# Re-staggered attention/router pipeline (router logits moved to PSUM bank 7, loop unrolled by two), batched expert-index loads, and an FFN job pipeline one stage deeper

A Trainium2 kernel in raw Bass, reviewed for correctness before it was run.

## The reference

~~~python
import numpy as np
import jax
import jax.numpy as jnp
def _softmax(x, axis=-1):
    return jax.nn.softmax(x, axis=axis)
def _gelu(x):
    return jax.nn.gelu(x, approximate=True)
def _silu(x):
    return jax.nn.silu(x)
def _sigmoid(x):
    return jax.nn.sigmoid(x)
def _layernorm(x, axis=-1, eps=1e-05):
    m = jnp.mean(x, axis=axis, keepdims=True)
    v = jnp.var(x, axis=axis, keepdims=True)
    return (x - m) / jnp.sqrt(v + eps)
def _scatter_add(tgt, idx, src, axis=0):
    return tgt.at[idx].add(src)
def _segment_sum(src, seg, n):
    return jax.ops.segment_sum(src, seg, n)
kernel_name = 'mk_xattn_ffn_d1_seqx_r8_c1fb85'
def setup_inputs(seed: int=0):
    np.random.seed(seed)
    _w = jnp.asarray
    def _rec_inputs():
        import jax
        import jax.numpy as jnp
        _rk = jax.random.key(seed)
        x = 7.22e-05 + 1 * jax.random.normal(jax.random.fold_in(_rk, 1), (32, 64, 128), jnp.float32)
        _lenS = 64 - jax.random.randint(jax.random.fold_in(_rk, 7), (32,), 0, max(1, 64 // 4) + 1, jnp.int32)
        _lenS2 = 64 - jax.random.randint(jax.random.fold_in(_rk, 8), (32,), 0, max(1, 64 // 4) + 1, jnp.int32)
        _ctx_768P = jax.random.normal(jax.random.fold_in(_rk, 11), (32, 16, 96), jnp.float32)
        _ctx_768c = jax.random.dirichlet(jax.random.fold_in(_rk, 511), 0.3 * jnp.ones((16,), jnp.float32), (32, 64))
        _ctx_768t = jnp.einsum('bsk,bkd->bsd', _ctx_768c, _ctx_768P)
        _ctx_768t = _ctx_768t * jax.lax.rsqrt(jnp.mean(jnp.square(_ctx_768t)) + 1e-12) * 0.953939
        ctx_768 = -0.000191848 + 0.999787 * (_ctx_768t + 0.3 * jax.random.normal(jax.random.fold_in(_rk, 611), (32, 64, 96), jnp.float32))
        return (x, ctx_768)
    x, ctx_768 = _rec_inputs()
    def _L0_xattn_setup():
        import jax, jax.numpy as jnp
        import numpy as np
        Q_DIM = 128
        KV_DIM = 96
        HEADS = 16
        DK = Q_DIM // HEADS
        key = jax.random.key(seed)
        ks = jax.random.split(key, 6)
        B, T_q, T_kv = (4, 256, 256)
        s_q = 1.0 / np.sqrt(Q_DIM)
        s_kv = 1.0 / np.sqrt(KV_DIM)
        return {'q_tokens': jax.random.normal(ks[0], (B, T_q, Q_DIM), jnp.float32), 'kv_tokens': jax.random.normal(ks[1], (B, T_kv, KV_DIM), jnp.float32), 'Wq': jax.random.normal(ks[2], (Q_DIM, Q_DIM), jnp.float32) * s_q, 'Wk': jax.random.normal(ks[3], (Q_DIM, KV_DIM), jnp.float32) * s_kv, 'Wv': jax.random.normal(ks[4], (Q_DIM, KV_DIM), jnp.float32) * s_kv, 'Wo': jax.random.normal(ks[5], (Q_DIM, Q_DIM), jnp.float32) * s_q}
    _L0_xattn_all = _L0_xattn_setup()
    _L0_xattn_in = {k: v for k, v in _L0_xattn_all.items() if k in ('Wq', 'Wk', 'Wv', 'Wo')}
    del _L0_xattn_all
    def _L0_ffn_setup():
        import jax, jax.numpy as jnp
        import numpy as np
        B, S, D, E, F = (2, 256, 128, 8, 512)
        key = jax.random.key(seed)
        ks = jax.random.split(key, 4)
        return {'hidden_states': jax.random.normal(ks[0], (B, S, D), dtype=jnp.float32), 'Wr': jax.random.normal(ks[1], (D, E), dtype=jnp.float32) * (1.0 / np.sqrt(D)), 'W1': jax.random.normal(ks[2], (E, D, F), dtype=jnp.float32) * (1.0 / np.sqrt(D)), 'b1': jnp.zeros((E, F), dtype=jnp.float32), 'W2': jax.random.normal(ks[3], (E, F, D), dtype=jnp.float32) * (1.0 / np.sqrt(F)), 'b2': jnp.zeros((E, D), dtype=jnp.float32)}
    _L0_ffn_all = _L0_ffn_setup()
    _L0_ffn_in = {k: v for k, v in _L0_ffn_all.items() if k in ('Wr', 'W1', 'b1', 'W2', 'b2')}
    del _L0_ffn_all
    return {'x': x, 'ctx_768': ctx_768, 'L0_xattn_Wq': _L0_xattn_in['Wq'], 'L0_xattn_Wk': _L0_xattn_in['Wk'], 'L0_xattn_Wv': _L0_xattn_in['Wv'], 'L0_xattn_Wo': _L0_xattn_in['Wo'], 'L0_ffn_Wr': _L0_ffn_in['Wr'], 'L0_ffn_W1': _L0_ffn_in['W1'], 'L0_ffn_b1': _L0_ffn_in['b1'], 'L0_ffn_W2': _L0_ffn_in['W2'], 'L0_ffn_b2': _L0_ffn_in['b2']}
def reference(x, ctx_768, L0_xattn_Wq, L0_xattn_Wk, L0_xattn_Wv, L0_xattn_Wo, L0_ffn_Wr, L0_ffn_W1, L0_ffn_b1, L0_ffn_W2, L0_ffn_b2):
    import jax
    import jax.numpy as jnp
    def _L0_xattn_ref(q_tokens, kv_tokens, Wq, Wk, Wv, Wo):
        import jax, jax.numpy as jnp
        import numpy as np
        Q_DIM = 128
        KV_DIM = 96
        HEADS = 16
        DK = Q_DIM // HEADS
        B, T_q, _ = q_tokens.shape
        T_kv = kv_tokens.shape[1]
        q = q_tokens @ Wq.T
        k = kv_tokens @ Wk.T
        v = kv_tokens @ Wv.T
        q = q.reshape(B, T_q, HEADS, DK).transpose(0, 2, 1, 3)
        k = k.reshape(B, T_kv, HEADS, DK).transpose(0, 2, 1, 3)
        v = v.reshape(B, T_kv, HEADS, DK).transpose(0, 2, 1, 3)
        scale = 1.0 / jnp.sqrt(jnp.asarray(DK, q.dtype))
        attn = jnp.einsum('bhqd,bhkd->bhqk', q, k) * scale
        attn = jax.nn.softmax(attn, axis=-1)
        out = jnp.einsum('bhqk,bhkd->bhqd', attn, v)
        out = out.transpose(0, 2, 1, 3).reshape(B, T_q, Q_DIM)
        return out @ Wo.T
    def _L0_ffn_ref(hidden_states, Wr, W1, b1, W2, b2):
        import jax, jax.numpy as jnp
        import numpy as np
        B, S, D, E, F = (2, 256, 128, 8, 512)
        b, s, d = hidden_states.shape
        e = Wr.shape[1]
        x = hidden_states.reshape(b * s, d)
        router_logits = x @ Wr
        router_probs = jax.nn.softmax(router_logits, axis=-1)
        expert_idx = jnp.argmax(router_probs, axis=-1)
        p_max = jnp.max(router_probs, axis=-1, keepdims=True)
        def expert_mlp(w1, bb1, w2, bb2):
            h = jax.nn.gelu(x @ w1 + bb1, approximate=False)
            return h @ w2 + bb2
        outs = jax.vmap(expert_mlp)(W1, b1, W2, b2)
        onehot = jax.nn.one_hot(expert_idx, e, dtype=x.dtype)
        next_states = jnp.einsum('te,etd->td', onehot, outs)
        out = p_max * next_states
        return out.reshape(b, s, d)
    x = x + _L0_xattn_ref(_layernorm(x, axis=-1), ctx_768, L0_xattn_Wq, L0_xattn_Wk, L0_xattn_Wv, L0_xattn_Wo)
    x = x + _L0_ffn_ref(_layernorm(x, axis=-1), L0_ffn_Wr, L0_ffn_W1, L0_ffn_b1, L0_ffn_W2, L0_ffn_b2)
    return x
_drawn_inputs = setup_inputs
def setup_inputs(seed=0):
    import zlib
    import numpy as np
    out = dict(_drawn_inputs(seed))
    spreads = {'L0_ffn_b1': (0.0, 0.355), 'L0_ffn_b2': (0.0, 0.1)}
    factors = {}
    for name, (base, spread) in spreads.items():
        noise = np.random.default_rng([zlib.crc32(name.encode()), seed]).standard_normal(out[name].shape)
        drawn = base * np.exp(spread * noise) if base else spread * noise
        out[name] = jnp.asarray(drawn.astype(out[name].dtype))
    for name, factor in factors.items():
        out[name] = (out[name] * factor).astype(out[name].dtype)
    return out
~~~

## The kernel before

This version passed the check below.

Parts that the change does not touch are left out, as marked.

~~~python
import numpy as np
from contextlib import ExitStack
import concourse.bass as bass
from concourse import mybir
from concourse.alu_op_type import AluOpType as ALU
B, S, D = 32, 64, 128
KV = 96
H = 16
DK = D // H
E, F = 8, 512
P = 128
TOK = B * S
TILES = TOK // P
GROUPS = 4
GB = B // GROUPS
GT = TILES // GROUPS
GC = TOK // GROUPS
HP = H // 2
C = HP // 2
VC = 2 * DK + 2
FC = F // P
RW = D + 4
MEAN, VAR, RSTD, TOP = D, D + 1, D + 2, D + 3
SLOTS = TILES
CODES = E * SLOTS
JOBS = TILES + E - 1
JC = JOBS + 1
EARLY = TILES - 4
EPS = 1e-5
KV_PARTS = {"wk": D, "wv": D, "ctx_t": TOK}
CONST_PARTS = {"ident": P, "wq": D, "wo": D, "wr": E, "parity": 2, "first": E, "token1": TILES, "count_up": P, "partition": 1}
CONST16_PARTS = {"tri": P, "position": P, "code_row": CODES}
NOWHERE = 4095
def build(nc, a):
    f32, f16, i32, u32 = mybir.dt.float32, mybir.dt.float16, mybir.dt.int32, mybir.dt.uint32
    ACT, AX = mybir.ActivationFunctionType, mybir.AxisListType
    ds = bass.ds
    ctx = ExitStack()
    with ctx:
        def sb(name, shape, dt=f32):
            return ctx.enter_context(nc.sbuf_tensor(name, shape, dt))
        def sem(name):
            return ctx.enter_context(nc.semaphore(name))
# ... lines 44 to 87 left out
        xn2_t = sb("xn2_t", [D, P])
        top = sb("top", [P, 1])
        logit = sb("logit", [P, TILES, E])
        gexp = sb("gexp", [P, E])
        gsum = sb("gsum", [P, TILES])
# ... lines 93 to 97 left out
        rank = sb("rank", [P, TILES])
        rank_i = sb("rank_i", [P, TILES], i32)
        slot_i = sb("slot_i", [P, TILES], i32)
        pos = sb("pos", [P, TILES])
        code = sb("code", [P, TILES])
        where_pos = k_diag[:, 0, 0:TILES * P // 2].bitcast(f16).rearrange("p (t n) -> p t n", n=P)
        where_code = k_diag[:, 0, TILES * P // 2:TILES * P].bitcast(f16).rearrange("p (t n) -> p t n", n=CODES)
        cnt_i = sb("cnt_i", [P, 2, E], i32)
        ends = sb("ends", [P, E])
        past = sb("past", [P, JC, E])
        past_n = sb("past_n", [P, JC, E])
        job = sb("job", [P, 4, JC])
        job_i = sb("job_i", [P, JC], i32)
        pick = sb("pick", [CODES, JC])
        table = sb("table", [CODES, P])
        slots = sb("slots", [P, JC])
        empty = sb("empty", [P, JC])
        from_row = sb("from_row", [P, JC], i32)
        to_row = sb("to_row", [P, JC], i32)
        w1 = sb("w1", [D, E * F])
        w2 = sb("w2", [P, E * FC * D])
        b1 = sb("b1", [P, E * F])
        b2 = sb("b2", [P, E * D])
        NG, NR, NI = 6, 3, 3
        gathered = sb("gathered", [P, NG, RW])
        from_now = sb("from_now", [P, 2, NI], i32)
        to_now = sb("to_now", [P, 2, NI], i32)
        xf = sb("xf", [P, 2, D])
        xf_t = sb("xf_t", [D, 2, P])
# ... lines 127 to 130 left out
        bank = [ctx.enter_context(nc.psum_tensor(f"bank{i}", [P, 512], f32)) for i in range(8)]
        x_mid = nc.dram_tensor("x_mid", [TOK, RW], f32, kind="Internal").ap()
# ... lines 133 to 152 left out
        x2t_done, x2t_out, route_done, top_done, logit_done, gsum_done, row_done = (
            sem("x2t_done"), sem("x2t_out"), sem("route_done"), sem("top_done"),
            sem("logit_done"), sem("gsum_done"), sem("row_done"))
        row_kept, rows_out = sem("row_kept"), sem("rows_out")
        dve_met, pool_met = sem("dve_met"), sem("pool_met")
# ... lines 158 to 161 left out
        from_done, to_done = sem("from_done"), sem("to_done")
        got = [sem(f"got{k}") for k in range(NG)]
        put = [sem(f"put{k}") for k in range(NR)]
        xf_done, xft_done, xft_out, h_done, hid_done, ht_done, gelu_done, y_done, yb_done, res_done = (
            sem("xf_done"), sem("xft_done"), sem("xft_out"), sem("h_done"), sem("hid_done"),
            sem("ht_done"), sem("gelu_done"), sem("y_done"), sem("yb_done"), sem("res_done"))
        def after(eng, s, n):
            if not (isinstance(n, int) and n <= 0):
                eng.wait_ge(s, n)
        def pipeline(eng, iteration, steady, loop_end, end):
            for i in range(steady):
                iteration(i)
            with eng.Fori(steady, loop_end) as i:
                iteration(i)
            for i in range(loop_end, end):
                iteration(i)
        def valid(i, n):
            return not isinstance(i, int) or 0 <= i < n
        def has_job(q, n):
            return not isinstance(q, int) or 0 <= n < JOBS
        FIRST = NR + 2
        AHEAD = 4
        def all_jobs(eng, do_job, at_start):
            at_start(0, 0, FIRST)
            for n in range(FIRST):
                do_job(0, n)
            turns = (JOBS - FIRST - AHEAD) // NG
            with eng.Fori(0, turns) as q:
                at_start(q, FIRST, NG)
                for n in range(FIRST, FIRST + NG):
                    do_job(q, n)
            at_start(0, FIRST + turns * NG, JOBS - FIRST - turns * NG)
            for n in range(FIRST + turns * NG, JOBS):
                do_job(0, n)
        def at(i, n):
            return isinstance(i, int) and i == n
        LAG_XM, LAG_ROUTE, LAG_LOGIT, LAG_ROW = 3, 4, 5, 6
        PEEL, ATT_END = LAG_ROW, TILES + LAG_ROW
        def place_v(g, m, half, par):
            n = g * GB + m
            dst = v_diag[half * S:(half + 1) * S, n:n + GB - 1:2, :, par, half * DK:(half + 1) * DK]
            src = bank[3 + g % 2][m * S:(m + 1) * S, :].rearrange("p (t c m h d) -> p t c m h d", t=GT, m=2, h=2, d=DK)[:, :, :, half, par, :]
            return dst, src
        block = ctx.enter_context(nc.Block())
        @block.sync
        def _(sp):
# ... lines 208 to 228 left out
            with sp.Fori(0, TILES) as t:
                sp.wait_ge(row_kept, t + 1)
                sp.wait_ge(row_done, t + 1)
                sp.dma_start(mid[:, ds(t, 1), :], rows[:, ds(t, 1), :]).then_inc(rows_out, 16)
        @block.tensor
        def _(pe):
            mm = nc.tensor.matmul
            def project_q(g):
                pe.wait_ge(xt_out, g + 1)
                after(pe, q_out, g - 1)
                mm(bank[6 + g % 2][:, :], wq[:, :], q_t[:, g * GC:(g + 1) * GC], start=True, stop=True).then_inc(q_done, 1)
            k_banks = (0, 1, 2, 5)
            pe.wait_ge(ctx_in[0], 16)
            for g in range(GROUPS):
                if g == 1:
                    pe.wait_ge(ctx_in[1], 16)
                mm(bank[k_banks[g]][:, :], wk[:, :], ctx_t[:, g * GC:(g + 1) * GC], start=True, stop=True).then_inc(k_done, 1)
            for g in range(GROUPS):
                after(pe, v_out0, 4 * (g - 1))
# ... lines 248 to 267 left out
            def half_step(p, j):
                b = 2 * p + j
                if valid(b, B):
                    pe.wait_ge(q_par_done, b + 1)
                    after(pe, sub_done, b - 1)
                    mm(bank[j][:, :], q_par[:, j, :, :], k_diag[:, :, ds(b * S, S)], start=True, stop=True).then_inc(s_done, 1)
                if valid(b - 1, B):
                    pe.wait_ge(sub_done, b)
# ... lines 276 to 279 left out
                if valid(b - 2, B):
                    pe.wait_ge(exp_done, b - 1)
                    if j == 0:
                        after(pe, o_done, p - 1)
                    else:
                        pe.wait_ge(v_now_done, p)
                    for c in range(C):
                        for m in range(2):
                            n = 2 * c + m
                            last = mm(bank[4][j * S:(j + 1) * S, n * VC:(n + 1) * VC], p_t[:, j, n * S:(n + 1) * S],
                                      v_now[:, c, m, :] if j else v_diag[:, ds(b - 2, 1), c, m, :], start=True, stop=True)
                    last.then_inc(pv_done, 1)
            def iteration(p):
                if at(p, GT):
                    pe.wait_ge(k_diag_in[1], HP * 16)
                half_step(p, 0)
                if valid(p - 2, TILES):
                    pe.wait_ge(o_done, p - 1)
                    after(pe, ot_out, p - 2)
                    nc.tensor.transpose(bank[6][:, 0:P], o_sb[:, :], ident[:, :]).then_inc(ot_done, 1)
                if valid(p - LAG_ROUTE, TILES):
                    pe.wait_ge(xn2_done, p - LAG_ROUTE + 1)
                    after(pe, logit_done, p - LAG_ROUTE)
                    nc.tensor.transpose(bank[5][:, 0:P], xn2[:, :], ident[:, :]).then_inc(x2t_done, 1)
                half_step(p, 1)
                if valid(p - 2, TILES):
                    pe.wait_ge(ot_out, p - 1)
                    after(pe, xm_done, p - 2)
                    mm(bank[7][:, 0:D], o_t[:, :], wo[:, :], start=True, stop=True).then_inc(proj_done, 1)
                if valid(p - LAG_ROUTE, TILES):
                    pe.wait_ge(x2t_out, p - LAG_ROUTE + 1)
                    mm(bank[5][:, P:P + E], xn2_t[:, :], wr[:, :], start=True, stop=True).then_inc(route_done, 1)
                if at(p, TILES + 1):
                    count(0, EARLY)
                if at(p, TILES + 2):
                    mark(0, EARLY)
            def count(t0, t1):
                pe.wait_ge(onehot_done, 1 if t0 == 0 else 2)
                out = bank[0][:, 0:(TILES + 1) * E].rearrange("p (t e) -> p t e", e=E)
                last_t = TILES - 1
                mm(out[:, t0:t1, :], tri[:, :], onehot[:, t0:t1, :], start=t0 == 0, stop=False, skip_group_check=True)
                for t in range(t0, t1):
                    n = TILES - t
                    last = mm(out[:, t + 1:TILES + 1, :], ones[:, :], onehot[:, t:t + 1, :].to_broadcast([P, n, E]),
                              start=False, stop=t == last_t, skip_group_check=True)
                last.then_inc(rank_done, 1)
            def mark(t0, t1):
                pe.wait_ge(places_done, 1 if t0 == 0 else 2)
                for t in range(t0, t1):
                    last = mm(bank[1][0:CODES, 0:P], where_code[:, t, :], where_pos[:, t, :], start=t == 0, stop=t == TILES - 1)
                if t1 == TILES:
                    last.then_inc(table_done, 1)
            pipeline(pe, iteration, PEEL, TILES, ATT_END)
            count(EARLY, TILES)
            mark(EARLY, TILES)
            pe.wait_ge(table_out, 1)
            pe.wait_ge(jobs_done, 1)
            mm(bank[2][:, 0:JC], table[:, :], pick[:, :], start=True, stop=True).then_inc(slots_done, 1)
            pe.wait_ge(ffn_in, 4 * 16)
            pe.wait_ge(jobs_done, 1)
            pe.wait_ge(index_done, 1)
            def expert_of(j):
                return pe.value_load(job_i[0:1, ds(j, 1)], min_val=0, max_val=E - 1)
            def transpose_x(q, n):
                j, k = q * NG + n, n % 2
                pe.wait_ge(xf_done, j + 1)
                after(pe, xft_out, j - 1)
                nc.tensor.transpose(bank[6 + k][:, 0:P], xf[:, k, :], ident[:, :]).then_inc(xft_done, 1)
            def up(q, n):
                j, k = q * NG + n, n % 2
                pe.wait_ge(xft_out, j + 1)
                after(pe, hid_done, j - 1)
                mm(bank[k][:, :], xf_t[:, k, :], w1[:, ds(expert[n] * F, F)], start=True, stop=True).then_inc(h_done, 1)
            def transpose_h(q, n):
                j, k = q * NG + n, n % 2
                pe.wait_ge(hid_done, j + 1)
                after(pe, gelu_done, j - 1)
                for c in range(FC):
                    last = nc.tensor.transpose(bank[2 + k][:, c * P:(c + 1) * P], hid[:, k, c * P:(c + 1) * P], ident[:, :])
                last.then_inc(ht_done, 1)
            def down(q, n):
                j, k = q * NG + n, n % 2
                e = expert[n]
                pe.wait_ge(gelu_done, j + 1)
                after(pe, yb_done, j - 1)
                for c in range(FC):
                    last = mm(bank[4 + k][:, 0:D], hid_t[:, k, c * P:(c + 1) * P], w2[:, ds(e * (FC * D) + c * D, D)],
                              start=c == 0, stop=c == FC - 1)
                last.then_inc(y_done, 1)
            expert = {}
            def load_experts(q, n, count):
                for m in range(n - 1, n + count):
                    if has_job(q, m):
                        expert[m] = expert_of(q * NG + m)
            def do_job(q, n):
                up(q, n)
                if has_job(q, n - 1):
                    down(q, n - 1)
                if has_job(q, n + 2):
                    transpose_x(q, n + 2)
                transpose_h(q, n)
            transpose_x(0, 0)
            transpose_x(0, 1)
            all_jobs(pe, do_job, load_experts)
            down(0, JOBS - 1)
        @block.scalar
        def _(act):
            go = nc.scalar.activation
            act.wait_ge(zero_set, 1)
            go(k_diag[:, :, 0:GC], zero[:, 0:1].unsqueeze(2).to_broadcast([P, HP, GC]), ACT.Copy).then_inc(zeroed[0], 1)
            k_banks = (0, 1, 2, 5)
            for g in range(GROUPS):
                act.wait_ge(k_done, g + 1)
                go(k_t[:, g * GC:(g + 1) * GC], bank[k_banks[g]][:, :], ACT.Copy).then_inc(k_out, 1)
            for h in range(2):
                r = slice(h * S, (h + 1) * S)
                last = go(v_diag[r, :, :, :, (1 - h) * DK:(2 - h) * DK].rearrange("p b c m d -> p (b c m) d"),
                          zero[r, 0:1].unsqueeze(2).to_broadcast([S, B * C * 2, DK]), ACT.Copy)
            last.then_inc(v_fixed, 1)
            for g in range(GROUPS):
                act.wait_ge(v_done, g + 1)
                for half in range(2):
                    for par in range(2):
                        go(*place_v(g, 1, half, par), ACT.Copy).then_inc(v_out1, 1)
            def move_q(g):
                act.wait_ge(q_done, g + 1)
                go(q_t[:, g * GC:(g + 1) * GC], bank[6 + g % 2][:, :], ACT.Copy).then_inc(q_out, 1)
            for g in range(GROUPS):
                act.wait_ge(xt_done, g + 1)
                go(q_t[:, g * GC:(g + 1) * GC], bank[k_banks[g]][:, :], ACT.Copy).then_inc(xt_out, 1)
                if g:
                    move_q(g - 1)
            move_q(GROUPS - 1)
            def exps(b, j):
                act.wait_ge(st_done, b + 1)
                after(act, pv_done, b - 1)
                go(p_t[:, j, :], bank[2 + j][:, :], ACT.Exp, scale=float(DK) ** -0.5).then_inc(exp_done, 1)
            def iteration(p):
                if valid(2 * p - 1, B):
                    exps(2 * p - 1, 1)
                if valid(p - 2, TILES):
                    act.wait_ge(ot_done, p - 1)
                    after(act, proj_done, p - 2)
                    go(o_t[:, :], bank[6][:, 0:P], ACT.Copy).then_inc(ot_out, 1)
                if valid(2 * p, B):
                    exps(2 * p, 0)
                if valid(p - LAG_ROUTE, TILES):
                    act.wait_ge(x2t_done, p - LAG_ROUTE + 1)
                    after(act, route_done, p - LAG_ROUTE)
                    go(xn2_t[:, :], bank[5][:, 0:P], ACT.Copy).then_inc(x2t_out, 1)
                if valid(p - LAG_LOGIT, TILES):
                    t = p - LAG_LOGIT
                    after(act, gsum_done, t)
                    act.wait_ge(logit_done, t + 1)
                    go(gexp[:, :], logit[:, ds(t, 1), :].rearrange("p a e -> p (a e)"), ACT.Exp,
                       accum_out=gsum[:, ds(t, 1)]).then_inc(gsum_done, 1)
            pipeline(act, iteration, PEEL, TILES, ATT_END)
            def move_x(q, n):
                j, k = q * NG + n, n % 2
                act.wait_ge(xft_done, j + 1)
                after(act, h_done, j - 1)
                go(xf_t[:, k, :], bank[6 + k][:, 0:P], ACT.Copy).then_inc(xft_out, 1)
            def gelu(q, n):
                j, k = q * NG + n, n % 2
                act.wait_ge(ht_done, j + 1)
                after(act, y_done, j - 1)
                go(hid_t[:, k, :], bank[2 + k][:, :], ACT.Gelu).then_inc(gelu_done, 1)
            def do_job(q, n):
                if has_job(q, n + 2):
                    move_x(q, n + 2)
                gelu(q, n)
            act.wait_ge(table_done, 1)
            go(table[:, :], bank[1][0:CODES, 0:P], ACT.Copy).then_inc(table_out, 1)
            move_x(0, 0)
            move_x(0, 1)
            all_jobs(act, do_job, lambda q, n, count: None)
        @block.vector
        def _(dve):
            v = nc.vector
            v.memset(k_diag[:, :, GC:2 * GC], 0.0).then_inc(zeroed[1], 1)
            for half in range(2):
                dve.wait_ge(x_in[half], 16)
                for t in range(half * 2 * GT, (half + 1) * 2 * GT):
                    v.bn_stats(stats[:, t, :], rows[:, t, 0:D]).then_inc(stats_done, 1)
                dve.wait_ge(stats_done, (half + 1) * 2 * GT)
                for t in range(half * 2 * GT, (half + 1) * 2 * GT):
# ... lines 466 to 471 left out
            for half in range(2):
                dve.wait_ge(rstd1_done, half + 1)
                for t in range(half * 2 * GT, (half + 1) * 2 * GT):
                    v.tensor_scalar(xn[:, t, :], rows[:, t, 0:D], moments[:, t, 0:1], rstd1[:, t:t + 1],
                                    ALU.subtract, ALU.mult).then_inc(xn_done, 1)
                move_v(2 * half)
                move_v(2 * half + 1)
            weighted = bank[4][:, 0:2 * C * VC].rearrange("p (n w) -> p n w", w=VC)
            def largest(b, j):
                dve.wait_ge(s_done, b + 1)
                v.reduce_max(s_max[:, j, :], bank[j][:, :].rearrange("p (h k) -> p h k", h=HP), AX.X).then_inc(max_done, 1)
            def shift(b, j):
                dve.wait_ge(max_done, b + 1)
                after(dve, st_done, b - 1)
                v.tensor_tensor(s_sub[:, j, :].rearrange("p (h k) -> p h k", h=HP), bank[j][:, :].rearrange("p (h k) -> p h k", h=HP),
                                s_max[:, j, :].unsqueeze(2).to_broadcast([P, HP, S]), ALU.subtract).then_inc(sub_done, 1)
            def iteration(p):
                o, m, r, w = p - 2, p - LAG_XM, p - LAG_LOGIT, p - LAG_ROW
                if valid(o, TILES):
                    dve.wait_ge(pv_done, 2 * (o + 1))
                    v.reciprocal(den[:, :, :], weighted[:, :, 2 * DK:VC]).then_inc(den_done, 1)
                if valid(m, TILES):
                    dve.wait_ge(proj_done, m + 1)
                    after(dve, row_kept, m)
                    v.tensor_tensor(row[:, 0:D], bank[7][:, 0:D], rows[:, ds(m, 1), 0:D].rearrange("p a d -> p (a d)"), ALU.add).then_inc(xm_done, 1)
                if valid(o, TILES):
                    dve.wait_ge(den_done, o + 1)
                    after(dve, ot_done, o)
                    v.tensor_tensor(o_sb[:, :].rearrange("p (n m d) -> p n m d", n=2 * C, m=2),
                                    weighted[:, :, 0:2 * DK].rearrange("p n (m d) -> p n m d", m=2),
                                    den[:, :, :].unsqueeze(3).to_broadcast([P, 2 * C, 2, DK]), ALU.mult).then_inc(o_done, 1)
                if valid(r, TILES):
                    dve.wait_ge(route_done, r + 1)
                    v.reduce_max(top[:, :], bank[5][:, P:P + E], AX.X).then_inc(top_done, 1)
                if valid(2 * p, B):
                    largest(2 * p, 0)
                if valid(r, TILES):
                    dve.wait_ge(top_done, r + 1)
                    v.tensor_scalar(logit[:, ds(r, 1), :].rearrange("p a e -> p (a e)"), bank[5][:, P:P + E],
                                    top[:, :], None, ALU.subtract).then_inc(logit_done, 1)
                if at(p, TILES):
                    choose(0, EARLY)
                if valid(m, TILES):
                    dve.wait_ge(xm_done, m + 1)
                    v.bn_stats(stats2[:, :], row[:, 0:D]).then_inc(stats2_done, 1)
                if valid(2 * p, B):
                    shift(2 * p, 0)
                if valid(m, TILES):
                    dve.wait_ge(stats2_done, m + 1)
                    dve.sem_inc(dve_met, 1)
                    v.bn_aggr(row[:, MEAN:VAR + 1], stats2[:, :]).then_inc(moments2_done, 1)
                if valid(w, TILES):
                    dve.wait_ge(gsum_done, w + 1)
                    v.reciprocal(rows[:, ds(w, 1), TOP:RW].rearrange("p a d -> p (a d)"), gsum[:, ds(w, 1)]).then_inc(row_done, 1)
                if valid(2 * p + 1, B):
                    largest(2 * p + 1, 1)
                if valid(2 * p + 1, B):
                    shift(2 * p + 1, 1)
                if at(p, TILES + 1):
                    locate(0, EARLY)
                if at(p, TILES + 2):
                    place(0, EARLY)
            steps = [0]
            def then(ins):
                steps[0] += 1
                ins.then_inc(step, 1)
                dve.wait_ge(step, steps[0])
            def choose(t0, t1):
                n = t1 - t0
                dve.wait_ge(logit_done, t1)
                if t0 == 0:
                    dve.wait_ge(const_in, 16)
                    dve.wait_ge(const16_in, 16)
                t = slice(t0, t1)
                then(v.scalar_tensor_tensor(cand[:, t, :], logit[:, t, :], 0.0, first[:, :].unsqueeze(1).to_broadcast([P, n, E]),
                                            ALU.is_ge, ALU.mult))
                then(v.reduce_max(best[:, t], cand[:, t, :], AX.X))
                v.tensor_tensor(onehot[:, t, :], cand[:, t, :], best[:, t].unsqueeze(2).to_broadcast([P, n, E]), ALU.is_equal).then_inc(onehot_done, 1)
            def locate(t0, t1):
                n, t = t1 - t0, slice(t0, t1)
                dve.wait_ge(rank_done, 1 if t0 == 0 else 2)
                dve.wait_ge(onehot_done, 1 if t0 == 0 else 2)
                then(v.tensor_tensor(ranked[:, t, :], bank[0][:, t0 * E:t1 * E].rearrange("p (t e) -> p t e", e=E), onehot[:, t, :], ALU.mult))
                then(v.reduce_sum(rank[:, t], ranked[:, t, :], AX.X))
# ... lines 556 to 559 left out
            def place(t0, t1):
                for t in range(t0, t1):
                    v.tensor_scalar(where_pos[:, t, :], position[:, :], pos[:, t:t + 1], None, ALU.is_equal)
                    last = v.tensor_scalar(where_code[:, t, :], code_row[:, :], code[:, t:t + 1], token1[:, t:t + 1], ALU.is_equal, ALU.mult)
                last.then_inc(places_done, 1)
            pipeline(dve, iteration, PEEL, TILES, ATT_END)
            choose(EARLY, TILES)
            locate(EARLY, TILES)
            place(EARLY, TILES)
            then(v.tensor_single_scalar(cnt_i[:, 0, :], bank[0][:, TILES * E:(TILES + 1) * E], float(P - 1), ALU.add))
            then(v.tensor_single_scalar(cnt_i[:, 1, :], cnt_i[:, 0, :], 7, ALU.arith_shift_right))
            tiles_of = cnt_i[:, 1, :]
            then(v.tensor_tensor_scan(ends[:, :], tiles_of, tiles_of, 0.0, ALU.add, ALU.bypass))
            jobs = count_up[:, 0:JC]
            then(v.tensor_tensor(past[:, :, :], jobs.unsqueeze(2).to_broadcast([P, JC, E]),
                                 ends[:, :].unsqueeze(1).to_broadcast([P, JC, E]), ALU.is_ge))
            v.tensor_tensor(past_n[:, :, :], past[:, :, :], tiles_of.unsqueeze(1).to_broadcast([P, JC, E]), ALU.mult)
            then(v.reduce_sum(job[:, 0, :], past[:, :, :], AX.X))
            v.reduce_sum(job[:, 1, :], past_n[:, :, :], AX.X)
            then(v.scalar_tensor_tensor(job[:, 2, :], job[:, 0, :], float(SLOTS), jobs, ALU.mult, ALU.add))
            then(v.tensor_tensor(job[:, 3, :], job[:, 2, :], job[:, 1, :], ALU.subtract))
            v.tensor_single_scalar(job_i[:, :], job[:, 0, :], float(E - 1), ALU.min)
            v.tensor_scalar(pick[:, :], job[:, 3, :], partition[:, :], None, ALU.is_equal).then_inc(jobs_done, 1)
            dve.wait_ge(slots_done, 1)
            v.tensor_scalar(from_row[:, :], bank[2][:, 0:JC], -1.0, 0.0, ALU.add, ALU.max)
            then(v.tensor_scalar(empty[:, :], bank[2][:, 0:JC], 0.0, float(NOWHERE + 1), ALU.is_equal, ALU.mult))
            v.scalar_tensor_tensor(to_row[:, :], empty[:, :], -1.0, bank[2][:, 0:JC], ALU.add, ALU.add).then_inc(index_done, 1)
            def expert_of(j):
                return dve.value_load(job_i[0:1, ds(j, 1)], min_val=0, max_val=E - 1)
            def norm_x(q, n):
                j, k, g = q * NG + n, n % 2, n % NG
                dve.wait_ge(got[g], (q + n // NG + 1) * 16)
                after(dve, xft_done, j - 1)
                v.tensor_scalar(xf[:, k, :], gathered[:, g, 0:D], gathered[:, g, MEAN:MEAN + 1],
                                gathered[:, g, RSTD:RSTD + 1], ALU.subtract, ALU.mult).then_inc(xf_done, 1)
            def bias_h(q, n):
                j, k = q * NG + n, n % 2
                dve.wait_ge(h_done, j + 1)
                after(dve, ht_done, j - 1)
                v.tensor_tensor(hid[:, k, :], bank[k][:, :], b1[:, ds(expert[n] * F, F)], ALU.add).then_inc(hid_done, 1)
            def finish(q, n):
                j, k, g, r = q * NG + n, n % 2, n % NG, n % NR
                dve.wait_ge(y_done, j + 1)
                v.tensor_tensor(yb[:, k, :], bank[4 + k][:, 0:D], b2[:, ds(expert[n] * D, D)], ALU.add).then_inc(yb_done, 1)
                dve.wait_ge(yb_done, j + 1)
                after(dve, put[r], (q * (NG // NR) + n // NR) * 16)
                v.scalar_tensor_tensor(res[:, r, :], yb[:, k, :], gathered[:, g, TOP:RW], gathered[:, g, 0:D],
                                       ALU.mult, ALU.add).then_inc(res_done, 1)
            expert = {}
            def load_experts(q, n, count):
                for m in range(n - 1, n + count):
                    if has_job(q, m):
                        expert[m] = expert_of(q * NG + m)
            def do_job(q, n):
                bias_h(q, n)
                if has_job(q, n - 1):
                    finish(q, n - 1)
                if has_job(q, n + 3):
                    norm_x(q, n + 3)
            dve.wait_ge(ffn_in, 4 * 16)
            for n in range(3):
                norm_x(0, n)
            all_jobs(dve, do_job, load_experts)
            finish(0, JOBS - 1)
        @block.gpsimd
        def _(pool):
            g_ = nc.gpsimd
            n_filled = [0]
            def alone(ins):
                n_filled[0] += 1
                ins.then_inc(filled, 1)
                pool.wait_ge(filled, n_filled[0])
            g_.memset(zero[:, :], 0.0).then_inc(zero_set, 1)
# ... lines 633 to 653 left out
            def spread_q(b, j):
                after(pool, s_done, b - 1)
                pool.sem_inc(pool_met, 1)
                g_.tensor_tensor(q_par[:, j, :, :], q_t[:, ds(b * S, S)].unsqueeze(1).to_broadcast([P, 2, S]),
                                 parity[:, :].unsqueeze(2).to_broadcast([P, 2, S]), ALU.mult).then_inc(q_par_done, 1)
            def iteration(p):
                if valid(2 * p + 1, B):
                    spread_q(2 * p + 1, 1)
                if valid(2 * p - 1, B):
                    after(pool, pv_done, 2 * p - 2)
                    pool.sem_inc(pool_met, 1)
                    g_.tensor_copy(v_now[:, :, :, :], v_diag[:, ds(2 * p - 1, 1), :, :, :].rearrange("p a c m w -> p (a c) m w")).then_inc(v_now_done, 1)
                if valid(2 * p + 2, B):
                    spread_q(2 * p + 2, 0)
                if valid(p - LAG_XM, TILES):
# ... lines 669 to 672 left out
                    g_.tensor_tensor(row[:, RSTD:TOP], vare[:, :], neg_half[:, 0:1], ALU.pow).then_inc(rstd2_done, 1)
                    g_.tensor_tensor(xc[:, :], row[:, 0:D], row[:, MEAN:VAR].to_broadcast([P, D]), ALU.subtract).then_inc(rstd2_done, 1)
                    pool.wait_ge(rstd2_done, 2 * (t + 1))
                    after(pool, x2t_done, t)
                    g_.tensor_tensor(xn2[:, :], xc[:, :], row[:, RSTD:TOP].to_broadcast([P, D]), ALU.mult).then_inc(xn2_done, 1)
                    g_.tensor_copy(rows[:, ds(t, 1), 0:TOP].rearrange("p a d -> p (a d)"), row[:, 0:TOP]).then_inc(row_kept, 1)
            spread_q(0, 0)
            pipeline(pool, iteration, PEEL, TILES - 1, TILES + LAG_XM)
            pool.wait_ge(rows_out, TILES * 16)
            pool.wait_ge(index_done, 1)
            def copy_indices(q, n, now, row, s):
                g_.tensor_copy(now[:, n // NI % 2, :], row[:, ds(q * NG + n, NI)]).then_inc(s, 1)
                pool.wait_ge(s, q * (NG // NI) + n // NI + 1)
                pool.sem_inc(pool_met, 1)
            def gather(q, n):
                j, g = q * NG + n, n % NG
                if not (isinstance(q, int) and n < NG):
                    pool.wait_ge(res_done, j - NG + 1)
                    pool.sem_inc(pool_met, 1)
                if n % NI == 0:
                    copy_indices(q, n, from_now, from_row, from_done)
                g_.indirect_dma_start(out=gathered[:, g, :], out_offset=None, in_=x_mid,
                                      in_offset=bass.IndirectOffsetOnAxis(ap=from_now[:, n // NI % 2, n % NI:n % NI + 1].bitcast(u32), axis=0)).then_inc(got[g], 16)
            def scatter(q, n):
                j, r = q * NG + n, n % NR
                pool.wait_ge(res_done, j + 1)
                pool.sem_inc(pool_met, 1)
                if n % NI == 0:
                    copy_indices(q, n, to_now, to_row, to_done)
                g_.indirect_dma_start(out=a["out"], out_offset=bass.IndirectOffsetOnAxis(ap=to_now[:, n // NI % 2, n % NI:n % NI + 1].bitcast(u32), axis=0),
                                      in_=res[:, r, :], in_offset=None, bounds_check=TOK - 1, oob_is_err=False).then_inc(put[r], 16)
            def do_job(q, n):
                if has_job(q, n + AHEAD):
                    gather(q, n + AHEAD)
                if has_job(q, n - 2):
                    scatter(q, n - 2)
            for n in range(AHEAD):
                gather(0, n)
            all_jobs(pool, do_job, lambda q, n, count: None)
            scatter(0, JOBS - 2)
            scatter(0, JOBS - 1)
            for r in range(NR):
                pool.wait_ge(put[r], len(range(r, JOBS, NR)) * 16)
    return nc
_INS = ["x", "kv_in", "consts", "consts16", "w1", "b1", "w2", "b2"]
def kernel(x, ctx_768, L0_xattn_Wq, L0_xattn_Wk, L0_xattn_Wv, L0_xattn_Wo,
           L0_ffn_Wr, L0_ffn_W1, L0_ffn_b1, L0_ffn_W2, L0_ffn_b2):
    import concourse.bacc as bacc
    from concourse.bass_utils import run_bass_kernel_spmd
    c = np.ascontiguousarray
    data = {
# ... lines 724 to 727 left out
        "wo": c(np.asarray(L0_xattn_Wo).T.reshape(C, 2, 2, DK, D).transpose(0, 2, 1, 3, 4)).reshape(D, D),
        "wr": c(np.asarray(L0_ffn_Wr)),
        "w1": c(np.asarray(L0_ffn_W1).transpose(1, 0, 2)).reshape(D, E * F),
        "b1": c(np.asarray(L0_ffn_b1)).reshape(E * F),
# ... lines 732 to 747 left out
    for name in _INS:
        arrays[f"in_{name}"] = data[name]
        aps[name] = nc.dram_tensor(f"in_{name}", data[name].shape, mybir.dt.from_np(data[name].dtype), kind="ExternalInput").ap()
    aps["out"] = nc.dram_tensor("out_x", [TOK, D], mybir.dt.float32, kind="ExternalOutput").ap()
# ... lines 752 to 755 left out
~~~

## The change

The change hides latency in both phases. In attention, the transpose of the normalised row and the router matmul go into different iterations, the router logits move from bank 5 into the free columns of bank 7, and the hardware loop runs two iterations per turn. In the FFN, the hidden transpose trails `up` by one job and `down` trails it by two. The expert numbers of a whole turn are loaded together from `job_i`, which is laid out as four windows of eight.

~~~diff
--- before.py
+++ after.py
@@ -106,9 +106,9 @@
         ends = sb("ends", [P, E])
         past = sb("past", [P, JC, E])
         past_n = sb("past_n", [P, JC, E])
         job = sb("job", [P, 4, JC])
-        job_i = sb("job_i", [P, JC], i32)
+        job_i = sb("job_i", [P, 4 * 8], i32)
         pick = sb("pick", [CODES, JC])
         table = sb("table", [CODES, P])
         slots = sb("slots", [P, JC])
         empty = sb("empty", [P, JC])
@@ -170,11 +170,13 @@
                 eng.wait_ge(s, n)
         def pipeline(eng, iteration, steady, loop_end, end):
             for i in range(steady):
                 iteration(i)
-            with eng.Fori(steady, loop_end) as i:
-                iteration(i)
-            for i in range(loop_end, end):
+            turns = (loop_end - steady) // 2
+            with eng.Fori(0, turns) as i:
+                iteration(2 * i + steady)
+                iteration(2 * i + steady + 1)
+            for i in range(steady + 2 * turns, end):
                 iteration(i)
         def valid(i, n):
             return not isinstance(i, int) or 0 <= i < n
         def has_job(q, n):
@@ -192,11 +194,17 @@
                     do_job(q, n)
             at_start(0, FIRST + turns * NG, JOBS - FIRST - turns * NG)
             for n in range(FIRST + turns * NG, JOBS):
                 do_job(0, n)
+        def experts_of(engine, q, n):
+            turn, m0 = (0, 0) if n == 0 else ((n - FIRST) // NG + 1, n - 2)
+            _, e = nc.values_load_multi_w_load_instructions(
+                job_i[0:1, ds((q + turn) * (NG + 2), NG + 2)], engines=[engine], min_val=0, max_val=E - 1,
+                skip_runtime_bounds_check_because="they are counts, so not negative, and the minimum with E - 1 is taken")
+            return {m0 + i: e[i] for i in range(NG + 2)}
         def at(i, n):
             return isinstance(i, int) and i == n
-        LAG_XM, LAG_ROUTE, LAG_LOGIT, LAG_ROW = 3, 4, 5, 6
+        LAG_XM, LAG_X2T, LAG_ROUTE, LAG_ROW = 3, 4, 5, 6
         PEEL, ATT_END = LAG_ROW, TILES + LAG_ROW
         def place_v(g, m, half, par):
             n = g * GB + m
             dst = v_diag[half * S:(half + 1) * S, n:n + GB - 1:2, :, par, half * DK:(half + 1) * DK]
@@ -297,19 +305,21 @@
                     pe.wait_ge(o_done, p - 1)
                     after(pe, ot_out, p - 2)
                     nc.tensor.transpose(bank[6][:, 0:P], o_sb[:, :], ident[:, :]).then_inc(ot_done, 1)
                 if valid(p - LAG_ROUTE, TILES):
-                    pe.wait_ge(xn2_done, p - LAG_ROUTE + 1)
-                    after(pe, logit_done, p - LAG_ROUTE)
+                    pe.wait_ge(x2t_out, p - LAG_ROUTE + 1)
+                    pe.wait_ge(xm_done, min(p - 2, TILES) if isinstance(p, int) else p - 2)
+                    mm(bank[7][:, P:P + E], xn2_t[:, :], wr[:, :], start=True, stop=True).then_inc(route_done, 1)
+                if valid(p - LAG_X2T, TILES):
+                    pe.wait_ge(xn2_done, p - LAG_X2T + 1)
+                    after(pe, x2t_out, p - LAG_X2T)
                     nc.tensor.transpose(bank[5][:, 0:P], xn2[:, :], ident[:, :]).then_inc(x2t_done, 1)
                 half_step(p, 1)
                 if valid(p - 2, TILES):
                     pe.wait_ge(ot_out, p - 1)
                     after(pe, xm_done, p - 2)
+                    after(pe, logit_done, p - LAG_ROUTE + 1)
                     mm(bank[7][:, 0:D], o_t[:, :], wo[:, :], start=True, stop=True).then_inc(proj_done, 1)
-                if valid(p - LAG_ROUTE, TILES):
-                    pe.wait_ge(x2t_out, p - LAG_ROUTE + 1)
-                    mm(bank[5][:, P:P + E], xn2_t[:, :], wr[:, :], start=True, stop=True).then_inc(route_done, 1)
                 if at(p, TILES + 1):
                     count(0, EARLY)
                 if at(p, TILES + 2):
                     mark(0, EARLY)
@@ -337,10 +347,8 @@
             mm(bank[2][:, 0:JC], table[:, :], pick[:, :], start=True, stop=True).then_inc(slots_done, 1)
             pe.wait_ge(ffn_in, 4 * 16)
             pe.wait_ge(jobs_done, 1)
             pe.wait_ge(index_done, 1)
-            def expert_of(j):
-                return pe.value_load(job_i[0:1, ds(j, 1)], min_val=0, max_val=E - 1)
             def transpose_x(q, n):
                 j, k = q * NG + n, n % 2
                 pe.wait_ge(xf_done, j + 1)
                 after(pe, xft_out, j - 1)
@@ -367,21 +375,21 @@
                               start=c == 0, stop=c == FC - 1)
                 last.then_inc(y_done, 1)
             expert = {}
             def load_experts(q, n, count):
-                for m in range(n - 1, n + count):
-                    if has_job(q, m):
-                        expert[m] = expert_of(q * NG + m)
+                expert.update(experts_of(mybir.EngineType.PE, q, n))
             def do_job(q, n):
                 up(q, n)
+                if has_job(q, n + 1):
+                    transpose_x(q, n + 1)
                 if has_job(q, n - 1):
-                    down(q, n - 1)
-                if has_job(q, n + 2):
-                    transpose_x(q, n + 2)
-                transpose_h(q, n)
+                    transpose_h(q, n - 1)
+                if has_job(q, n - 2):
+                    down(q, n - 2)
             transpose_x(0, 0)
-            transpose_x(0, 1)
             all_jobs(pe, do_job, load_experts)
+            transpose_h(0, JOBS - 1)
+            down(0, JOBS - 2)
             down(0, JOBS - 1)
         @block.scalar
         def _(act):
             go = nc.scalar.activation
@@ -422,14 +430,14 @@
                     after(act, proj_done, p - 2)
                     go(o_t[:, :], bank[6][:, 0:P], ACT.Copy).then_inc(ot_out, 1)
                 if valid(2 * p, B):
                     exps(2 * p, 0)
+                if valid(p - LAG_X2T, TILES):
+                    act.wait_ge(x2t_done, p - LAG_X2T + 1)
+                    after(act, route_done, p - LAG_X2T)
+                    go(xn2_t[:, :], bank[5][:, 0:P], ACT.Copy).then_inc(x2t_out, 1)
                 if valid(p - LAG_ROUTE, TILES):
-                    act.wait_ge(x2t_done, p - LAG_ROUTE + 1)
-                    after(act, route_done, p - LAG_ROUTE)
-                    go(xn2_t[:, :], bank[5][:, 0:P], ACT.Copy).then_inc(x2t_out, 1)
-                if valid(p - LAG_LOGIT, TILES):
-                    t = p - LAG_LOGIT
+                    t = p - LAG_ROUTE
                     after(act, gsum_done, t)
                     act.wait_ge(logit_done, t + 1)
                     go(gexp[:, :], logit[:, ds(t, 1), :].rearrange("p a e -> p (a e)"), ACT.Exp,
                        accum_out=gsum[:, ds(t, 1)]).then_inc(gsum_done, 1)
@@ -444,16 +452,17 @@
                 act.wait_ge(ht_done, j + 1)
                 after(act, y_done, j - 1)
                 go(hid_t[:, k, :], bank[2 + k][:, :], ACT.Gelu).then_inc(gelu_done, 1)
             def do_job(q, n):
-                if has_job(q, n + 2):
-                    move_x(q, n + 2)
-                gelu(q, n)
+                if has_job(q, n + 1):
+                    move_x(q, n + 1)
+                if has_job(q, n - 1):
+                    gelu(q, n - 1)
             act.wait_ge(table_done, 1)
             go(table[:, :], bank[1][0:CODES, 0:P], ACT.Copy).then_inc(table_out, 1)
             move_x(0, 0)
-            move_x(0, 1)
             all_jobs(act, do_job, lambda q, n, count: None)
+            gelu(0, JOBS - 1)
         @block.vector
         def _(dve):
             v = nc.vector
             v.memset(k_diag[:, :, GC:2 * GC], 0.0).then_inc(zeroed[1], 1)
@@ -485,9 +494,9 @@
                 after(dve, st_done, b - 1)
                 v.tensor_tensor(s_sub[:, j, :].rearrange("p (h k) -> p h k", h=HP), bank[j][:, :].rearrange("p (h k) -> p h k", h=HP),
                                 s_max[:, j, :].unsqueeze(2).to_broadcast([P, HP, S]), ALU.subtract).then_inc(sub_done, 1)
             def iteration(p):
-                o, m, r, w = p - 2, p - LAG_XM, p - LAG_LOGIT, p - LAG_ROW
+                o, m, r, w = p - 2, p - LAG_XM, p - LAG_ROUTE, p - LAG_ROW
                 if valid(o, TILES):
                     dve.wait_ge(pv_done, 2 * (o + 1))
                     v.reciprocal(den[:, :, :], weighted[:, :, 2 * DK:VC]).then_inc(den_done, 1)
                 if valid(m, TILES):
@@ -499,19 +508,10 @@
                     after(dve, ot_done, o)
                     v.tensor_tensor(o_sb[:, :].rearrange("p (n m d) -> p n m d", n=2 * C, m=2),
                                     weighted[:, :, 0:2 * DK].rearrange("p n (m d) -> p n m d", m=2),
                                     den[:, :, :].unsqueeze(3).to_broadcast([P, 2 * C, 2, DK]), ALU.mult).then_inc(o_done, 1)
-                if valid(r, TILES):
-                    dve.wait_ge(route_done, r + 1)
-                    v.reduce_max(top[:, :], bank[5][:, P:P + E], AX.X).then_inc(top_done, 1)
                 if valid(2 * p, B):
                     largest(2 * p, 0)
-                if valid(r, TILES):
-                    dve.wait_ge(top_done, r + 1)
-                    v.tensor_scalar(logit[:, ds(r, 1), :].rearrange("p a e -> p (a e)"), bank[5][:, P:P + E],
-                                    top[:, :], None, ALU.subtract).then_inc(logit_done, 1)
-                if at(p, TILES):
-                    choose(0, EARLY)
                 if valid(m, TILES):
                     dve.wait_ge(xm_done, m + 1)
                     v.bn_stats(stats2[:, :], row[:, 0:D]).then_inc(stats2_done, 1)
                 if valid(2 * p, B):
@@ -522,10 +522,19 @@
                     v.bn_aggr(row[:, MEAN:VAR + 1], stats2[:, :]).then_inc(moments2_done, 1)
                 if valid(w, TILES):
                     dve.wait_ge(gsum_done, w + 1)
                     v.reciprocal(rows[:, ds(w, 1), TOP:RW].rearrange("p a d -> p (a d)"), gsum[:, ds(w, 1)]).then_inc(row_done, 1)
+                if valid(r, TILES):
+                    dve.wait_ge(route_done, r + 1)
+                    v.reduce_max(top[:, :], bank[7][:, P:P + E], AX.X).then_inc(top_done, 1)
                 if valid(2 * p + 1, B):
                     largest(2 * p + 1, 1)
+                if valid(r, TILES):
+                    dve.wait_ge(top_done, r + 1)
+                    v.tensor_scalar(logit[:, ds(r, 1), :].rearrange("p a e -> p (a e)"), bank[7][:, P:P + E],
+                                    top[:, :], None, ALU.subtract).then_inc(logit_done, 1)
+                if at(p, TILES):
+                    choose(0, EARLY)
                 if valid(2 * p + 1, B):
                     shift(2 * p + 1, 1)
                 if at(p, TILES + 1):
                     locate(0, EARLY)
@@ -577,16 +586,16 @@
             then(v.reduce_sum(job[:, 0, :], past[:, :, :], AX.X))
             v.reduce_sum(job[:, 1, :], past_n[:, :, :], AX.X)
             then(v.scalar_tensor_tensor(job[:, 2, :], job[:, 0, :], float(SLOTS), jobs, ALU.mult, ALU.add))
             then(v.tensor_tensor(job[:, 3, :], job[:, 2, :], job[:, 1, :], ALU.subtract))
-            v.tensor_single_scalar(job_i[:, :], job[:, 0, :], float(E - 1), ALU.min)
+            for turn in range(4):
+                j0 = 0 if turn == 0 else FIRST - 2 + (turn - 1) * NG
+                v.tensor_single_scalar(job_i[:, turn * (NG + 2):(turn + 1) * (NG + 2)], job[:, 0, j0:j0 + NG + 2], float(E - 1), ALU.min)
             v.tensor_scalar(pick[:, :], job[:, 3, :], partition[:, :], None, ALU.is_equal).then_inc(jobs_done, 1)
             dve.wait_ge(slots_done, 1)
             v.tensor_scalar(from_row[:, :], bank[2][:, 0:JC], -1.0, 0.0, ALU.add, ALU.max)
             then(v.tensor_scalar(empty[:, :], bank[2][:, 0:JC], 0.0, float(NOWHERE + 1), ALU.is_equal, ALU.mult))
             v.scalar_tensor_tensor(to_row[:, :], empty[:, :], -1.0, bank[2][:, 0:JC], ALU.add, ALU.add).then_inc(index_done, 1)
-            def expert_of(j):
-                return dve.value_load(job_i[0:1, ds(j, 1)], min_val=0, max_val=E - 1)
             def norm_x(q, n):
                 j, k, g = q * NG + n, n % 2, n % NG
                 dve.wait_ge(got[g], (q + n // NG + 1) * 16)
                 after(dve, xft_done, j - 1)
@@ -606,21 +615,20 @@
                 v.scalar_tensor_tensor(res[:, r, :], yb[:, k, :], gathered[:, g, TOP:RW], gathered[:, g, 0:D],
                                        ALU.mult, ALU.add).then_inc(res_done, 1)
             expert = {}
             def load_experts(q, n, count):
-                for m in range(n - 1, n + count):
-                    if has_job(q, m):
-                        expert[m] = expert_of(q * NG + m)
+                expert.update(experts_of(mybir.EngineType.DVE, q, n))
             def do_job(q, n):
                 bias_h(q, n)
-                if has_job(q, n - 1):
-                    finish(q, n - 1)
-                if has_job(q, n + 3):
-                    norm_x(q, n + 3)
+                if has_job(q, n + 2):
+                    norm_x(q, n + 2)
+                if has_job(q, n - 2):
+                    finish(q, n - 2)
             dve.wait_ge(ffn_in, 4 * 16)
-            for n in range(3):
+            for n in range(2):
                 norm_x(0, n)
             all_jobs(dve, do_job, load_experts)
+            finish(0, JOBS - 2)
             finish(0, JOBS - 1)
         @block.gpsimd
         def _(pool):
             g_ = nc.gpsimd
@@ -703,15 +711,15 @@
                                       in_=res[:, r, :], in_offset=None, bounds_check=TOK - 1, oob_is_err=False).then_inc(put[r], 16)
             def do_job(q, n):
                 if has_job(q, n + AHEAD):
                     gather(q, n + AHEAD)
-                if has_job(q, n - 2):
-                    scatter(q, n - 2)
+                if has_job(q, n - 3):
+                    scatter(q, n - 3)
             for n in range(AHEAD):
                 gather(0, n)
             all_jobs(pool, do_job, lambda q, n, count: None)
-            scatter(0, JOBS - 2)
-            scatter(0, JOBS - 1)
+            for n in range(JOBS - 3, JOBS):
+                scatter(0, n)
             for r in range(NR):
                 pool.wait_ge(put[r], len(range(r, JOBS, NR)) * 16)
     return nc
 _INS = ["x", "kv_in", "consts", "consts16", "w1", "b1", "w2", "b2"]
~~~

## The check

The check is the build for the chip, then a run in the instruction-level simulator with its race detector on. The run must end, and the outputs must be finite and agree with the reference within bounds. The ways it can end:

A. it passes
B. a data race: two accesses to the same memory (SBUF, PSUM or DRAM) that nothing orders, a PSUM bank conflict among them
C. a semaphore race: a wait that different increments can meet, or an increment or clear that is not ordered with a wait and can change what the wait sees
D. deadlock or hang: instructions wait on each other for ever, whether the build finds the cycle, the simulator stops, or the run times out
E. NaN or inf turns up in an output or on the way
F. wrong values: finite, but they differ from the reference by more than the check allows
G. a read of memory that was never written or still holds another tile's data, or an access out of bounds
H. the build refuses the kernel: no space, an operand or instruction that the hardware rules do not allow, or a check of the builder such as low-precision accumulation
I. the chip stops the program with an error

## The review, before the run

Constants: TILES = 16, JOBS = 23, JC = 24, FIRST = 5, NG = 6, two FFN loop turns, PEEL = 6, ATT_END = 22.

**Loop split.** PE, ACT and DVE run 6..15 in five double turns, then 16..21. Pool has loop_end 15, so four double turns cover 6..13 and 14..18 are unrolled. No iteration is lost or repeated, and every `valid` that is taken as true inside the loops holds there.

**Expert windows.** The windows start at jobs 0, 3, 9 and 15, eight wide, so the last ends at 23 ≤ 24. `experts_of` gives keys 0..7, 3..10 (job q*6+key) and 15..22. `up(n)`, `down(n-2)`, `bias_h` and `finish` stay inside these. PE waits for `jobs_done`, and DVE waits for `slots_done`, which follows it. The loader's signature cannot be checked from the text.

**FFN.**
- `up` overwrites bank k only after `hid_done` ≥ j-1.
- `transpose_h(n-1)` waits for `gelu_done` ≥ j-2, and `down(n-2)` waits for `yb_done` ≥ j-3. Each count matches the previous user of that bank.
- `gather(m)` waits for `res_done` ≥ m-5. `finish(m-6)` now follows `norm_x(m-2)` on DVE, so the old `from_now` indices have been consumed.
- `finish(m)` needs `scatter(m-3)`, which needs only earlier results, so there is no cycle. The `to_done` counts reach 8 at job 21, as the waits ask. All tails drain.

**Bank 5.** PE writes it and ACT reads it. `after(pe, x2t_out, p - LAG_X2T)` guards reuse. `xn2_t` is guarded by `after(act, route_done, p - LAG_X2T)`.

**Bank 7, steady state.** PE writes the projection to columns 0:128 and the logits to 128:136. DVE reads both. The PSUM page of the Trainium skill says to guard by bank and quadrant, because accesses to disjoint columns of one bank still collide.
- The route matmul for p-5 waits for `xm_done` ≥ p-2, so the last projection has been read.
- The projection then waits for `after(pe, logit_done, p - LAG_ROUTE + 1)`, so route p-5 has been read.
- DVE reaches that logit after `largest(2p+1,1)`, which needs only `half_step(p,1)`, issued before the projection. There is no cycle.

**Bank 7, tail.** The only `logit_done` wait left on PE sits under `if valid(p - 2, TILES)`. That branch ends at p = 17, but routes continue at p = 18, 19 and 20.
- p = 18, route 13: the projection at p = 17 waited for `logit_done` ≥ 13, so logits 0..12 are read. Safe.
- p = 19, route 14: PE ran `mark(0, EARLY)` at p = 18, which waits for `places_done`. DVE increments that after logit 13 in its iteration 18. Safe, by accident.
- p = 20, route 15: the waits are `x2t_out` ≥ 16 and `xm_done` ≥ 16. The second was met long before.
  - `x2t_out` 16 comes from ACT iteration 19, which required `x2t_done` ≥ 16 and `route_done` ≥ 15. Both are PE increments.
  - ACT waits for logit 14 only in the `gsum` step after that copy. Its preceding `gsum` covers only logit 13.
  - `half_step`, `count` and `mark` contribute nothing at p = 19 or 20. The `xn2_done` ≥ 16 wait goes back to DVE's moments of iteration 18.

So PE may write `bank[7][:, P:P + E]` for tile 15 while DVE still runs `reduce_max(top...)` or the `logit` subtraction for tile 14 on the same words. Both chains start at route 14: DVE does two small reads, while PE and ACT do one transpose and one copy. The usual timing may keep the values right, but no semaphore orders the pair. The old code waited for `logit_done` on every transpose and so covered the tail.

The place least to be trusted is the route branch at p = 20.

Chances: A 0.12, B 0.76, C 0.02, D 0.02, E 0.01, F 0.02, G 0.01, H 0.04, I 0.00.

Forecast: B

## The result

The version failed with a data race.

~~~text
PsumBankConflict: PSUM bank conflict (core 0): PE WRITE(bank7) and the earlier DVE READ(bank7) both use PSUM bank 7, partitions 0-31, and nothing orders them: the earlier instruction is DVE instruction #286 and engine PE is only synchronized with DVE instructions through #283. Two engines may not access one 2048-byte PSUM bank within the same 32-partition quadrant at the same time, reads included and whether or not their bytes overlap (here partitions 0-127 on DVE and 0-127 on PE): the bank is one single-ported RAM per partition and the hardware does not arbitrate. On trn2 the NEFF runs to completion and NRT reports TRAINIUM_NC_ERROR_TYPE_PSUM_COLLISION (NRT_EXEC_COMPLETED_WITH_ERR, code 1004), a colliding read can return corrupted data and a colliding Activation or DVE write is mostly dropped; measured for every pairing of a PE write, an Activation read or write and a DVE read or write in one block, clean across quadrants and across banks. Order the two with a semaphore wait, or put them on different banks. (neuron-cc's scheduler fences such pairs, in a pass concourse does not run; Tile serializes the accesses to each PSUM bank.)
Prior Instruction I-2406 : DVE TensorScalarPtr wait:S[top_done]>=15 out=[dt.float32@logit_set+112:[[128, 128], [1, 8]]] in=[dt.float32@bank7_set+128:[[512, 128], [1, 8]], dt.float32@top_set:[[1, 128], [1, 1]]] op0=AluOpType.subtract reverse0=False op1=AluOpType.bypass reverse1=False apply_transpose=False is_tensor_scalar_addr=False is_scalar_tensor_tensor=False is_tensor_tensor_scan=False negate_second_output=False  update:S[logit_done]++1
Current Instruction I-759 :  PE Matmult wait:S[xm_done]>=16 out=[dt.float32@bank7_set+128:[[512, 128], [1, 8]]] in=[dt.float32@consts_set+384:[[547, 128], [1, 8]], dt.float32@xn2_t_set:[[128, 128], [1, 128]]] start_tensor_calc=True stop_tensor_calc=True tile_size=(128, 128) tile_position=(0, 0)  update:S[route_done]++1
~~~

## The repair

A later version passed the same check. Against the failing version:

~~~diff
--- before.py
+++ after.py
@@ -301,29 +301,31 @@
                 if at(p, GT):
                     pe.wait_ge(k_diag_in[1], HP * 16)
                 half_step(p, 0)
                 if valid(p - 2, TILES):
                     pe.wait_ge(o_done, p - 1)
                     after(pe, ot_out, p - 2)
                     nc.tensor.transpose(bank[6][:, 0:P], o_sb[:, :], ident[:, :]).then_inc(ot_done, 1)
                 if valid(p - LAG_ROUTE, TILES):
                     pe.wait_ge(x2t_out, p - LAG_ROUTE + 1)
-                    pe.wait_ge(xm_done, min(p - 2, TILES) if isinstance(p, int) else p - 2)
+                    if not (isinstance(p, int) and p - 2 > TILES):
+                        pe.wait_ge(xm_done, p - 2)
+                    after(pe, logit_done, p - LAG_ROUTE)
                     mm(bank[7][:, P:P + E], xn2_t[:, :], wr[:, :], start=True, stop=True).then_inc(route_done, 1)
                 if valid(p - LAG_X2T, TILES):
                     pe.wait_ge(xn2_done, p - LAG_X2T + 1)
                     after(pe, x2t_out, p - LAG_X2T)
                     nc.tensor.transpose(bank[5][:, 0:P], xn2[:, :], ident[:, :]).then_inc(x2t_done, 1)
                 half_step(p, 1)
                 if valid(p - 2, TILES):
                     pe.wait_ge(ot_out, p - 1)
                     after(pe, xm_done, p - 2)
-                    after(pe, logit_done, p - LAG_ROUTE + 1)
+                    after(pe, logit_done, min(p - LAG_ROUTE, TILES - 1) + 1 if isinstance(p, int) else p - LAG_ROUTE + 1)
                     mm(bank[7][:, 0:D], o_t[:, :], wo[:, :], start=True, stop=True).then_inc(proj_done, 1)
                 if at(p, TILES + 1):
                     count(0, EARLY)
                 if at(p, TILES + 2):
                     mark(0, EARLY)
             def count(t0, t1):
                 pe.wait_ge(onehot_done, 1 if t0 == 0 else 2)
                 out = bank[0][:, 0:(TILES + 1) * E].rearrange("p (t e) -> p t e", e=E)
                 last_t = TILES - 1
~~~

## Which parts matter

Each of these was run through the same check:

- only the part of the repair at lines 310 to 310 (from `pe.wait_ge(xm_done, min(p - 2, TILES) if isinstance(p, int) else p - 2`) of the failing version: passed the check
- only the part of the repair at lines 320 to 320 (from `after(pe, logit_done, p - LAG_ROUTE + 1)`) of the failing version: failed with a data race, as before

## Why

**The fault.** Two engines use bank 7 for the router. PE writes the logits with `mm(bank[7][:, P:P + E], xn2_t[:, :], wr[:, :], start=True, stop=True)`. DVE reads them in `reduce_max(top[:, :], ...)` and in the `tensor_scalar` that fills `logit`.

Before the next tile's logits are written, the previous tile's logits must have been read. In the failing version PE's only wait on `logit_done` in the printed code is `after(pe, logit_done, p - LAG_ROUTE + 1)`. It stands before the projection, under `if valid(p - 2, TILES)`.

The projection branch ends at p = 17. The route branch, `if valid(p - LAG_ROUTE, TILES)` with LAG_ROUTE = 5, runs to p = 20. The guard therefore ends three trips before the last of the writes it has to guard:

- **p = 18, route 13.** The projection at p = 17 waited for `logit_done` ≥ 13, so logits 0 to 12 have been read.
- **p = 19, route 14.** No `logit_done` wait covers logit 13. `mark(0, EARLY)`, at the end of p = 18, waits for `places_done`, which DVE increments after logit 13.
- **p = 20, route 15.** The waits are `x2t_out` ≥ 16 and `xm_done` ≥ 16. The ACT copy behind `x2t_out` 16 required `x2t_done` ≥ 16 and `route_done` ≥ 15, both of them PE's own increments. ACT waits for logit 14 only afterwards, in its `gsum` step.

**The message.** The DVE instruction writes `logit_set+112`, and 112 / 8 = 14, so it reads the logits of tile 14. It waits for `top_done` ≥ 15, which comes after route 14, so the PE matmul that conflicts with it must be route 15 at p = 20.

The listing is consistent with PE being synchronized through #283. If waits ride on instructions, as the printed ones do, DVE's trip 19 holds a reciprocal, the `reduce_max` and the subtraction, numbers 284 to 286. Number 283 is then the last instruction of `place`. Which instruction bears #283 is not printed.

**The repair.** The part at line 310 alone passed. It holds two edits, which were not run separately.

- The added line is `after(pe, logit_done, p - LAG_ROUTE)`, placed directly before the route matmul. At p = 20 it waits for `logit_done` ≥ 15, so the subtraction for tile 14 has completed. The `reduce_max` is covered as well, because the subtraction waits for `top_done`. At p = 19 the line also gives directly the order that came through `mark`.
- The `xm_done` edit keeps the same value up to p = 18 and drops the wait at p = 19 and 20, where it had already been met. Dropping a wait cannot add order, so by the code it has no part in the cure.

The part at line 320 alone failed as before, and the arithmetic says why. Inside its branch p is at most 17, so `min(p - LAG_ROUTE, TILES - 1) + 1` always equals `p - LAG_ROUTE + 1`. The edit changes nothing.

The added wait is a real cure: the write cannot start until the reads have finished. It cannot close a cycle at p = 20, because the last thing that logit 14 needs from PE is route 14, which PE issued one trip earlier. In the steady trips the projection of the trip before has already waited for the same count.

**Not settled.** The runs do not show whether the read and the write overlapped in simulated time, or whether the outputs would have been right with the checker off.

## On a chip

Nothing in the code keeps the write of tile 15 from overlapping the read of tile 14, and the PSUM page of the Trainium skill says that a PE write and a DVE read in one bank and quadrant at once end in status 1004 with wrong data in the read. Even without an exact overlap, a late DVE read would take tile 15's logits, because the two use the same words. Whether the timing on a chip would bring them together is not shown.

## The review in hindsight

The review named the fault, the trip and the pair of instructions. The deciding step was to compare the range of the guard with the range of the writes: "That branch ends at p = 17, but routes continue at p = 18, 19 and 20." It then followed each wait at p = 20 back to its source and found PE's own increments, an ACT step that covers nothing later than logit 13, and DVE steps no later than the moments of iteration 18.

Its remark that p = 19 is "Safe, by accident" through `mark` fits the tool's report that PE was synchronized with DVE only through #283.

No real flaw stands out in the part that decided the forecast.

## What to carry to other kernels

When a pipeline is re-staggered and a wait moves from one guarded branch to another, write down the first and last trip of the branch that waits and of the branch that needs the order. A wait that covers every steady trip can be missing in the drain. In PSUM, count this per bank and quadrant: results packed into free columns of a shared bank need an order between any two accesses to that bank and quadrant from different engines, reads against reads included. A wait that is met only by the waiting engine's own earlier increments, passed on through a third engine, does not by itself order it against the reader; see which of the reader's steps the third engine had waited for before it signalled.
